# A change to a kernel

A Trainium2 kernel in Tile for eight cores. Each change is traced through the code before it is run; then its result is given, and at the end why.

## The inputs

From the reference program:

~~~python
kernel_name = 'mk_xattn_ffn_d1_seqx_r8_830582'
~~~

The reference program's inputs, by name, type and shape, before any split over the cores:

~~~text
x: bfloat16 [128, 64, 128]
ctx_1024: bfloat16 [128, 64, 128]
L0_xattn_Wq: bfloat16 [128, 128]
L0_xattn_bq: bfloat16 [128]
L0_xattn_Wk: bfloat16 [128, 128]
L0_xattn_bk: bfloat16 [128]
L0_xattn_Wv: bfloat16 [128, 128]
L0_xattn_bv: bfloat16 [128]
L0_xattn_Wo: bfloat16 [128, 128]
L0_xattn_bo: bfloat16 [128]
L0_ffn_weight: bfloat16 [128, 128]
L0_ffn_bias: bfloat16 [128]
L0_ffn_so_conv_w: bfloat16 [32, 4]
L0_ffn_so_conv_b: bfloat16 [32]
L0_ffn_so_gamma: bfloat16 [32]
L0_ffn_so_beta: bfloat16 [32]
L0_ffn_so_lin_w: bfloat16 [128, 32]
L0_ffn_so_lin_b: bfloat16 [128]
L0_ffn_si_conv_w: bfloat16 [32, 4]
L0_ffn_si_conv_b: bfloat16 [32]
L0_ffn_si_gamma: bfloat16 [32]
L0_ffn_si_beta: bfloat16 [32]
L0_ffn_si_lin_w: bfloat16 [128, 32]
L0_ffn_si_lin_b: bfloat16 [128]
~~~

## The kernel

This version passes the check below.

~~~python
import ml_dtypes
import numpy as np
from concourse import mybir
F32 = mybir.dt.float32
BF16 = mybir.dt.bfloat16
ACTF = mybir.ActivationFunctionType
ALU = mybir.AluOpType
AX = mybir.AxisListType
EPS = 1e-5
NEG = -3.0e38
SAFE = 1.0e30
def input_shard_spec():
    return {
        "x": (("core_a", "core_b", "hbm"), None, None),
        "ctx_1024": (("core_a", "core_b", "hbm"), None, None),
    }
def _const_bf16():
    ident = np.eye(128, dtype=np.float32)
    ones_row = np.zeros((128, 128), np.float32)
    ones_row[0] = 1.0
    return np.concatenate([ident, ones_row], axis=1).astype(ml_dtypes.bfloat16)
def _const_f32():
    d = np.arange(128)
    mq = ((d[:, None] // 8) % 4 == np.arange(4)[None, :]).astype(np.float32)
    mb = (d[:, None] // 64 == np.arange(2)[None, :]).astype(np.float32)
    mbr = ((d[:, None] // 32) % 2 == np.arange(2)[None, :]).astype(np.float32)
    m4 = (d[:, None] // 4 == np.arange(32)[None, :]).astype(np.float32)
    return np.concatenate([mq, mb, mbr, m4], axis=1)
def _const_late():
    d = np.arange(128)
    fold = (d[:, None] % 64 == d[None, :] % 64).astype(np.float32) / 16.0
    ident = np.eye(128, dtype=np.float32)
    one = np.ones((128, 128), np.float32)
    epsr = np.tile(np.array([[0.0, EPS / 8.0]], np.float32), (128, 8))
    return np.concatenate([fold, ident, one, epsr], axis=1)
def kernel(tc, ins, outs):
    nc = tc.nc
    x, ctx, out = ins["x"], ins["ctx_1024"], outs[0]
    groups = [list(range(8))]
    d_cb = nc.inline_tensor(_const_bf16(), name="d_cb")
    d_cf = nc.inline_tensor(_const_f32(), name="d_cf")
    d_cl = nc.inline_tensor(_const_late(), name="d_cl")
    PE = nc.tensor
    isq = 1.0 / float(np.sqrt(np.float32(8.0)))
    def row(n):
        return ins[n].rearrange("(o d) -> o d", o=1)
    with (
        tc.sbuf_pool(name="w", bufs=1) as wp,
        tc.sbuf_pool(name="big", bufs=1) as bp,
        tc.sbuf_pool(name="work", bufs=3) as kp,
        tc.psum_pool(name="ps", bufs=2) as pp,
    ):
        x_sb = bp.tile([128, 4, 2, 128], BF16, name="x_sb")
        c_sb = bp.tile([128, 8, 128], BF16, name="c_sb")
        cb = wp.tile([128, 256], BF16, name="cb")
        cf = wp.tile([128, 40], F32, name="cf")
        cl = wp.tile([128, 400], F32, name="cl")
        wq = [wp.tile([128, 128], BF16, name="w_" + n) for n in "qkvo"]
        wff = wp.tile([128, 128], BF16, name="wff")
        lin = wp.tile([128, 2, 2, 32], BF16, name="lin")
        rowsA = wp.tile([3, 128], BF16, name="rowsA")
        rowsB = wp.tile([4, 128], BF16, name="rowsB")
        lrow = wp.tile([1, 512], BF16, name="lrow")
        every = wp.tile([128, 8, 2], F32, name="every")
        gath = bp.tile([128, 3, 8, 256], BF16, name="gath")
        gath3 = bp.tile([64, 2, 8, 256], BF16, name="gath3")
        xv = x.rearrange("(G b) (p tt) d -> G (b p) tt d", G=4, tt=2).rearrange("G p tt d -> p G tt d")
        cv = ctx.rearrange("(T b) k d -> T (b k) d", b=2).rearrange("T p d -> p T d")
        nc.scalar.dma_start(out=cb[:], in_=d_cb[:, :])
        nc.sync.dma_start(out=x_sb[:, 0:2, :, :], in_=xv[:, 0:2, :, :])
        nc.sync.dma_start(out=x_sb[:, 2, :, :], in_=xv[:, 2, :, :])
        nc.sync.dma_start(
            out=x_sb[:, 3, :, :],
            in_=x.rearrange("(G b) s d -> G (b s) d", G=4)[3].rearrange("(tt p) d -> p tt d", tt=2))
        nc.scalar.dma_start(out=c_sb[:, 0:4, :], in_=cv[:, 0:4, :])
        nc.sync.dma_start(out=wq[1][:], in_=ins["L0_xattn_Wk"][:, :])
        nc.sync.dma_start(out=wq[0][:], in_=ins["L0_xattn_Wq"][:, :])
        nc.sync.dma_start(out=cf[:], in_=d_cf[:, :])
        nc.sync.dma_start(out=wq[2][:], in_=ins["L0_xattn_Wv"][:, :])
        g = nc.gpsimd
        for i, n in enumerate(["bq", "bk", "bv"]):
            g.dma_start(out=rowsA[i : i + 1, :], in_=row("L0_xattn_" + n))
        nc.sync.dma_start(out=c_sb[:, 4:8, :], in_=cv[:, 4:8, :])
        nc.sync.dma_start(out=wq[3][:], in_=ins["L0_xattn_Wo"][:, :])
        for i, n in enumerate(["so", "si"]):
            g.dma_start(out=rowsB[0:1, i * 32 : i * 32 + 32], in_=row(f"L0_ffn_{n}_gamma"))
            g.dma_start(out=rowsB[1:2, i * 32 : i * 32 + 32], in_=row(f"L0_ffn_{n}_beta"))
            g.dma_start(out=rowsB[2 + i : 3 + i, :], in_=ins[f"L0_ffn_{n}_conv_w"].rearrange("(o g) f -> o (g f)", o=1))
        nc.sync.dma_start(out=lrow[:, 384:512], in_=row("L0_xattn_bo"))
        nc.sync.dma_start(out=cl[:], in_=d_cl[:, :])
        nc.sync.dma_start(out=wff[:], in_=ins["L0_ffn_weight"][:, :])
        for i, n in enumerate(["so", "si"]):
            nc.sync.dma_start(out=lin[:, 0, i, :], in_=ins[f"L0_ffn_{n}_lin_w"][:, :])
            nc.sync.dma_start(out=lrow[:, i * 128 : i * 128 + 128], in_=row(f"L0_ffn_{n}_lin_b"))
        nc.sync.dma_start(out=lrow[:, 256:384], in_=row("L0_ffn_bias"))
        ident, ones1 = cb[:, 0:128], cb[0:1, 128:256]
        c_mq, c_mb, c_mbr, c_m4 = cf[:, 0:4], cf[:, 4:6], cf[:, 6:8], cf[:, 8:40]
        c_fold, c_idf, c_one1, c_eps = cl[:, 0:128], cl[:, 128:256], cl[0:1, 256:384], cl[0:1, 384:400]
        ET = mybir.EngineType
        with (
            tc.collective(replica_groups=groups, shared_outs=[every[:], gath[:], gath3[:]], sems=6) as cc,
            tc.manual_schedule(engines={ET.PE, ET.DVE, ET.Activation, ET.Pool}),
        ):
            V, A, P = nc.vector, nc.scalar, nc.gpsimd
            A.preload_act_table(ACTF.Sqrt)
            warm = wp.tile([128, 128], BF16, name="warm")
            V.memset(warm[:], 0.0)
            wm_ps = pp.tile([128, 128], F32, name="wm_ps", tag="av")
            def spin(n):
                for _ in range(n):
                    PE.matmul(wm_ps[:], warm[:], warm[:], start=True, stop=True)
            spin(34)
            epsc = wp.tile([128, 1], F32, name="epsc")
            V.memset(epsc[:], EPS)
            onec = wp.tile([128, 1], BF16, name="onec")
            V.memset(onec[:], 1.0)
            half = wp.tile([128, 4], F32, name="half")
            V.memset(half[:], -0.5)
            st1 = bp.tile([128, 8, 6], F32, name="st1")
            mv1 = bp.tile([128, 8, 2], F32, name="mv1")
            rs1 = bp.tile([128, 8], F32, name="rs1")
            ve1 = bp.tile([128, 4], F32, name="ve1")
            xn1 = bp.tile([128, 8, 128], BF16, name="xn1")
            x8 = x_sb[:].rearrange("p a b d -> p (a b) d")
            wT = wp.tile([128, 4, 128], BF16, name="wT")
            ctxT = bp.tile([128, 8, 128], BF16, name="ctxT")
            kT = bp.tile([128, 1024], BF16, name="kT")
            vall = bp.tile([128, 8, 16, 2, 9], BF16, name="vall")
            xnT = bp.tile([128, 8, 128], BF16, name="xnT")
            qT = bp.tile([128, 1024], BF16, name="qT")
            qbd = bp.tile([128, 4, 1024], BF16, name="qbd")
            colsA = wp.tile([128, 3], F32, name="colsA")
            for b2 in range(2):
                P.tensor_copy(
                    vall[:, :, :, b2, 8].rearrange("p a b -> p (a b)"), c_mb[:, b2 : b2 + 1].broadcast_to([128, 128]))
            def stats1(r):
                for i in r:
                    V.bn_stats(st1[:, i, :], x8[:, i, :])
            def aggr1(r):
                for i in r:
                    V.bn_aggr(mv1[:, i, :], st1[:, i, :])
            def apply1(r):
                for i in r:
                    V.tensor_scalar(xn1[:, i, :], x8[:, i, :], mv1[:, i, 0:1], rs1[:, i : i + 1], ALU.subtract, ALU.mult)
            def wtr(i):
                t = pp.tile([128, 128], BF16, name="wT_ps", tag="mm")
                PE.transpose(t[:], wq[i][:], ident)
                return lambda f=A.copy: f(wT[:, i, :], t[:])
            def ctx_tr(hf):
                t = pp.tile([128, 4, 128], BF16, name="t_ps", tag="mm")
                for i in range(4):
                    PE.transpose(t[:, i, :], c_sb[:, hf * 4 + i, :], ident)
                d = ctxT[:, hf * 4 : hf * 4 + 4, :]
                return (lambda: A.copy(d, t[:])) if hf == 0 else (lambda: V.tensor_copy(d, t[:]))
            def x_tr(hf):
                t = pp.tile([128, 4, 128], BF16, name="xt_ps", tag="mm")
                for i in range(4):
                    PE.transpose(t[:, i, :], xn1[:, hf * 4 + i, :], ident)
                return lambda: V.tensor_copy(xnT[:, hf * 4 : hf * 4 + 4, :], t[:])
            def k_proj(hf):
                t = pp.tile([128, 512], F32, name="k_ps", **({"tag": "sc", "bufs": 3} if hf == 0 else {"tag": "mm"}))
                PE.matmul(t[:], wT[:, 1, :], ctxT[:, hf * 4 : hf * 4 + 4, :], start=True, stop=True)
                return lambda: A.activation(kT[:, hf * 512 : hf * 512 + 512], t[:], ACTF.Identity, bias=colsA[:, 1:2])
            def v_proj(hf):
                t = pp.tile([128, 4, 128], F32, name="v_ps", tag="mm")
                for i in range(4):
                    PE.matmul(t[:, i, :], ctxT[:, hf * 4 + i, :], wT[:, 2, :], start=True, stop=True)
                src = t[:].rearrange("p t (h e) -> p t h e", e=8)
                d = vall[:, hf * 4 : hf * 4 + 4, :, :, :]
                return (
                    lambda: A.activation(d[:, :, :, 0, 0:8], src, ACTF.Copy, scale=c_mb[:, 0:1]),
                    (lambda: V.tensor_scalar(d[:, :, :, 1, 0:8], src, c_mb[:, 1:2], None, ALU.mult)) if hf == 0 else
                    (lambda: A.activation(d[:, :, :, 1, 0:8], src, ACTF.Copy, scale=c_mb[:, 1:2])),
                )
            def q_proj(G, n):
                t = pp.tile([128, 256 * n], F32, name="q_ps", **({"tag": "sc", "bufs": 3} if G < 2 else {"tag": "mm"}))
                for i in range(n):
                    src = xnT[:, (G + i) * 2 : (G + i) * 2 + 2, :]
                    PE.matmul(
                        t[:, i * 256 : i * 256 + 256], wT[:, 0, :],
                        src if G + i == 3 else src.rearrange("d t p -> d p t"), start=True, stop=True)
                cs = slice(G * 256, (G + n) * 256)
                def ev():
                    if G == 0:
                        V.tensor_scalar(qT[:, cs], t[:], colsA[:, 0:1], None, ALU.add)
                    else:
                        A.activation(qT[:, cs], t[:], ACTF.Identity, bias=colsA[:, 0:1])
                def mask():
                    for j in range(4):
                        V.tensor_scalar(qbd[:, j, cs], qT[:, cs], c_mq[:, j : j + 1], None, ALU.mult)
                return ev, mask
            oT = bp.tile([128, 4, 256], BF16, name="oT")
            rl4 = bp.tile([128, 4, 32], F32, name="rl4")
            chk = bp.tile([128, 4, 32], BF16, name="chk")
            flag = wp.tile([1, 1], mybir.dt.int32, name="flag")
            xb = bp.tile([128, 4, 2, 128], F32, name="xb")
            x1 = bp.tile([128, 4, 2, 128], F32, name="x1")
            fx = bp.tile([128, 4, 2, 2, 128], BF16, name="fx")
            xn2T = bp.tile([128, 4, 2, 128], BF16, name="xn2T")
            xc_ps = pp.tile([128, 512], F32, name="xc_ps", tag="xc", bufs=1)
            bst = bp.tile([128, 2, 6], F32, name="bst")
            cmat = wp.tile([128, 2, 32], BF16, name="cmat")
            S = {}
            def scores(G, pair):
                for gq in pair:
                    S["sc", G, gq] = pp.tile([128, 512], F32, name="sc", tag="sc", bufs=3)
                for T2 in range(2):
                    for gq in pair:
                        for b2 in range(2):
                            c0 = G * 256 + T2 * 128 + b2 * 64
                            pr = slice(gq * 32, gq * 32 + 32)
                            PE.matmul(
                                S["sc", G, gq][b2 * 64 : b2 * 64 + 64, T2 * 256 : T2 * 256 + 256],
                                kT[pr, c0 : c0 + 64], qbd[pr, :, c0 : c0 + 64],
                                start=True, stop=True, tile_position=(gq * 32, b2 * 64))
            def ex(G, gq):
                pt = kp.tile([128, 2, 4, 64], BF16, name="pt", tag="pt", bufs=6)
                A.activation(pt[:].rearrange("p b c d -> p (b c d)"), S["sc", G, gq][:], ACTF.Exp, scale=isq)
                S["pt", G, gq] = pt
            def avmm(G, pair):
                if pair == QA:
                    S["av", G] = pp.tile([128, 2, 2, 8, 9], F32, name="av", tag="av")
                for T2 in range(2):
                    for j in range(4):
                        for gq in pair:
                            h2, hp = gq // 2, (gq % 2) * 4 + j
                            PE.matmul(
                                S["av", G][h2 * 64 : h2 * 64 + 64, T2, :, hp, :], S["pt", G, gq][:, T2, j, :],
                                vall[:, G * 2 + T2, gq * 4 + j, :, :], start=True, stop=True,
                                tile_position=(0, h2 * 64))
            QA, QB = (0, 2), (1, 3)
            def norm_o(G):
                rl = rl4[:, G, :]
                o = kp.tile([128, 2, 2, 8, 8], BF16, name="o", tag="o")
                avv = S["av", G][:].rearrange("p a b c e -> p (a b c) e")
                V.reciprocal(rl, avv[:, :, 8])
                V.tensor_tensor(
                    o[:].rearrange("p a b c e -> p (a b c) e"), avv[:, :, 0:8],
                    rl.unsqueeze(2).broadcast_to([128, 32, 8]), ALU.mult)
                V.tensor_tensor(chk[:, G, :], rl, avv[:, :, 8], ALU.add)
                S["o", G] = o
            def otr(G):
                oT_ps = pp.tile([128, 256], F32, name="oT_ps", tag="mm")
                for T2 in range(2):
                    for b2 in range(2):
                        for h2 in range(2):
                            c0 = T2 * 128 + b2 * 64
                            PE.matmul(
                                oT_ps[h2 * 64 : h2 * 64 + 64, c0 : c0 + 64],
                                S["o", G][:, T2, b2, :, :].rearrange("p a b -> p (a b)"),
                                ident[:, h2 * 64 : h2 * 64 + 64], start=True, stop=True, tile_position=(0, h2 * 64))
                return lambda: A.copy(oT[:, G, :], oT_ps[:])
            def wo(G):
                t = pp.tile([128, 2, 128], F32, name="wo_ps", tag="mm")
                for tt in range(2):
                    src = oT[:, G, tt * 128 : tt * 128 + 128] if G == 3 else (
                        oT[:, G, :].rearrange("p (a b) -> p a b", b=2)[:, :, tt])
                    PE.matmul(t[:, tt, :], src, wT[:, 3, :], start=True, stop=True)
                return lambda: V.tensor_tensor(x1[:, G, :, :], t[:], xb[:, G, :, :], ALU.add)
            def ln2a(G):
                st = kp.tile([128, 2, 6], F32, name="st2", tag="st2")
                mv = kp.tile([128, 2, 2], F32, name="mv2", tag="mv2")
                ve = kp.tile([128, 2], F32, name="ve2", tag="ve2")
                rs = kp.tile([128, 2], F32, name="rs2", tag="rs2")
                for i in range(2):
                    V.bn_stats(st[:, i, :], x1[:, G, i, :])
                for i in range(2):
                    V.bn_aggr(mv[:, i, :], st[:, i, :])
                V.tensor_scalar(ve[:], mv[:, :, 1], EPS, None, ALU.add)
                P.tensor_tensor(rs[:], ve[:], half[:, 0:2], ALU.pow)
                S["ln2", G] = mv, rs
            def ln2b(G):
                mv, rs = S["ln2", G]
                for i in range(2):
                    V.tensor_scalar(
                        fx[:, G, i, 1, :], x1[:, G, i, :], mv[:, i, 0:1], rs[:, i : i + 1], ALU.subtract, ALU.mult)
            def x2tr(G):
                t = pp.tile([128, 2, 128], BF16, name="x2t_ps", tag="mm")
                for tt in range(2):
                    PE.transpose(t[:, tt, :], fx[:, G, tt, 1, :], ident)
                return lambda: A.copy(xn2T[:, G, :, :], t[:])
            def conv(G):
                hf = G // 2
                hs = slice(hf * 64, hf * 64 + 64)
                cs = slice((G % 2) * 256, (G % 2) * 256 + 256)
                PE.matmul(
                    xc_ps[hs, cs], cmat[:].rearrange("p a b -> p (a b)"),
                    xn2T[:, G, :, :].rearrange("p a b -> p (a b)"), start=True, stop=True, tile_position=(0, hf * 64))
                return lambda: V.bn_stats(bst[hs, G % 2, :], xc_ps[hs, cs])
            stats1(range(0, 4))
            aggr1(range(0, 4))
            A.activation(rs1[:, 0:4], mv1[:, 0:4, 1], ACTF.Sqrt, bias=epsc[:])
            ev_c0 = ctx_tr(0)
            ev_c0()
            stats1(range(4, 6))
            V.reciprocal(rs1[:, 0:4], rs1[:, 0:4])
            e1 = wtr(1)
            e1()
            e0 = wtr(0)
            e0()
            spin(4)
            apply1(range(0, 4))
            stats1(range(6, 8))
            aggr1(range(4, 8))
            A.activation(rs1[:, 4:8], mv1[:, 4:8, 1], ACTF.Sqrt, bias=epsc[:])
            ev_k0 = k_proj(0)
            ev_x0 = x_tr(0)
            ca_ps = pp.tile([128, 3], BF16, name="ca_ps", tag="av")
            PE.transpose(ca_ps[:], rowsA[:], ident[0:3, 0:3])
            ev_x0()
            V.tensor_copy(colsA[:], ca_ps[:])
            ev_k0()
            A.preload_act_table(ACTF.Exp)
            e2 = wtr(2)
            e2(V.tensor_copy)
            spin(6)
            ev_q0, mask0 = q_proj(0, 1)
            ev_q1, mask1 = q_proj(1, 1)
            ev_q0()
            ev_q1()
            mask0()
            va, vb = v_proj(0)
            spin(8)
            e3 = wtr(3)
            e3(V.tensor_copy)
            scores(0, QA)
            ex(0, 0)
            va()
            spin(6)
            scores(0, (1,))
            mask1()
            ev_c1 = ctx_tr(1)
            spin(6)
            V.reciprocal(rs1[:, 4:8], rs1[:, 4:8])
            apply1(range(4, 8))
            ex(0, 2)
            vb()
            ex(0, 1)
            scores(0, (3,))
            spin(4)
            ev_x1 = x_tr(1)
            ev_x1()
            ev_c1()
            bvb = wp.tile([128, 128], BF16, name="bvb")
            P.tensor_copy(bvb[:], colsA[:, 2:3].broadcast_to([128, 128]))
            avmm(0, QA)
            scores(1, QA)
            bo_ps = pp.tile([128, 128], F32, name="bo_ps", tag="mm")
            PE.matmul(bo_ps[:], ones1, lrow[:, 384:512], start=True, stop=False)
            PE.matmul(bo_ps[:], bvb[:], wT[:, 3, :], start=False, stop=True)
            bo2 = wp.tile([128, 128], F32, name="bo2")
            V.tensor_copy(bo2[:], bo_ps[:])
            for G in range(4):
                P.tensor_tensor(
                    xb[:, G, :, :], x_sb[:, G, :, :], bo2[:].unsqueeze(1).broadcast_to([128, 2, 128]), ALU.add)
                if G == 1:
                    P.tensor_copy(rowsB[0:2, 64:128], rowsB[0:2, 0:64])
            ex(0, 3)
            ev_q2, mask2 = q_proj(2, 2)
            avmm(0, QB)
            ex(1, 0)
            scores(1, QB)
            norm_o(0)
            ex(1, 2)
            ev_q2()
            mask2()
            ev_k1 = k_proj(1)
            ex(1, 1)
            avmm(1, QA)
            ev_k1()
            ot = otr(0)
            ex(1, 3)
            va, vb = v_proj(1)
            ot()
            scores(2, QA)
            x1e = wo(0)
            colsB = wp.tile([128, 4], F32, name="colsB")
            x2e = None
            for W in range(2, 5):
                avmm(W - 1, QB)
                if W == 4:
                    norm_o(3)
                x1e()
                ln2a(W - 2)
                if W < 4:
                    ex(W, 0)
                    scores(W, QB)
                if W == 2:
                    va()
                    vb()
                if x2e:
                    x2e()
                    cv = conv(W - 3)
                if W < 4:
                    ex(W, 2)
                    norm_o(W - 1)
                    avmm(W, QA)
                    ex(W, 1)
                if W < 3:
                    scores(W + 1, QA)
                if W < 4:
                    ex(W, 3)
                ot = otr(W - 1)
                ot()
                if x2e:
                    cv()
                else:
                    cb_ps = pp.tile([128, 4], BF16, name="cb_ps", tag="mm")
                    PE.transpose(cb_ps[:], rowsB[:], ident[0:4, 0:4])
                    V.tensor_copy(colsB[:], cb_ps[:])
                ln2b(W - 2)
                x1e = wo(W - 1)
                spin(2)
                x2e = x2tr(W - 2)
                if W == 2:
                    for br in range(2):
                        V.tensor_scalar(cmat[:, br, :], c_m4, colsB[:, 2 + br : 3 + br], None, ALU.mult)
            ck_ps = pp.tile([1, 128], F32, name="ck_ps", tag="av")
            PE.matmul(ck_ps[:], onec[:], chk[:].rearrange("p a b -> p (a b)"), start=True, stop=True)
            cks = wp.tile([1, 1], F32, name="cks")
            V.tensor_reduce(cks[:], ck_ps[:], axis=AX.X, op=ALU.add)
            V.tensor_scalar(flag[:], cks[:], SAFE, None, ALU.is_le)
            safe = nc.values_load(flag[:], engines=[ET.PE, ET.DVE, ET.Activation, ET.Pool], min_val=0, max_val=1)
            x1e()
            ln2a(3)
            x2e()
            cv = conv(2)
            cv()
            ln2b(3)
            x2e = x2tr(3)
            x2e()
            cv = conv(3)
            cv()
            with tc.If(safe == 0, preferred_fallthrough_block=False):
                for G in range(4):
                    for gq in range(4):
                        pr = slice(gq * 32, gq * 32 + 32)
                        s_t = pp.tile([128, 8, 64], F32, name="s_t", tag="sc", bufs=3)
                        for T2 in range(2):
                            for b2 in range(2):
                                c0 = G * 256 + T2 * 128 + b2 * 64
                                for j in range(4):
                                    PE.matmul(
                                        s_t[b2 * 64 : b2 * 64 + 64, T2 * 4 + j, :], qbd[pr, j, c0 : c0 + 64],
                                        kT[pr, c0 : c0 + 64], start=True, stop=True, tile_position=(gq * 32, b2 * 64))
                        rm = kp.tile([128, 8], F32, name="rm", tag="rm")
                        V.tensor_reduce(rm[:], s_t[:], axis=AX.X, op=ALU.max)
                        sd = kp.tile([128, 8, 64], F32, name="sd", tag="sd", bufs=2)
                        V.tensor_tensor(sd[:], s_t[:], rm[:].unsqueeze(2).broadcast_to([128, 8, 64]), ALU.subtract)
                        se = kp.tile([128, 8, 64], BF16, name="se", tag="se", bufs=2)
                        A.activation(se[:], sd[:], ACTF.Exp, scale=isq)
                        e_ps = pp.tile([128, 8, 64], F32, name="e_ps", tag="sc", bufs=3)
                        for i in range(8):
                            for b2 in range(2):
                                PE.matmul(
                                    e_ps[b2 * 64 : b2 * 64 + 64, i, :], se[:, i, :], ident[:, b2 * 64 : b2 * 64 + 64],
                                    start=True, stop=True, tile_position=(0, b2 * 64))
                        pt = kp.tile([128, 2, 4, 64], BF16, name="pt", tag="pt", bufs=6)
                        V.tensor_copy(pt[:].rearrange("p a b c -> p (a b) c"), e_ps[:])
                        S["pt", G, gq] = pt
                    avmm(G, QA)
                    avmm(G, QB)
                    norm_o(G)
                    otr(G)()
                    wo(G)()
                    ln2a(G)
                    ln2b(G)
                    x2tr(G)()
                    conv(G)()
            bmv = kp.tile([128, 2], F32, name="bmv", tag="bmv")
            V.bn_aggr(bmv[:], bst[:].rearrange("p a b -> p (a b)"))
            pay = wp.tile([128, 2], F32, name="pay")
            A.mul(pay[:, 0:1], bmv[:, 0:1], -1.0)
            V.scalar_tensor_tensor(pay[:, 1:2], bmv[:, 0:1], bmv[:, 0:1], bmv[:, 1:2], ALU.mult, ALU.add)
            inc = cc.remote_dma_broadcast_einops(every[:], pay[:], remote_sem=cc.sems[5], repeat="R p f -> S p R f")
            cc.wait_inc(cc.sems[5], inc, acquire=[every[:]])
            A.preload_act_table(ACTF.Gelu)
            P.tensor_copy(lin[:, 1, :, :], lin[:, 0, :, :])
            lt_ps = pp.tile([128, 128], BF16, name="lt_ps", tag="mm")
            PE.transpose(lt_ps[:], lin[:].rearrange("c a b g -> c (a b g)"), ident)
            LIN = wp.tile([128, 2, 128], BF16, name="LIN")
            for br in range(2):
                V.tensor_scalar(LIN[:, br, :], lt_ps[:], c_mbr[:, br : br + 1], None, ALU.mult)
            def full(G):
                fu_ps = pp.tile([128, 2, 128], F32, name="fu_ps", tag="sc", bufs=3)
                for tt in range(2):
                    PE.matmul(fu_ps[:, tt, :], xn2T[:, G, tt, :], wff[:], start=True, stop=True)
                (V.tensor_copy if G == 0 else A.copy)(fx[:, G, :, 0, :], fu_ps[:])
            for G in range(3):
                full(G)
            s_ps = pp.tile([128, 8, 2], F32, name="s_ps", tag="av")
            s2 = s_ps[:].rearrange("p a b -> p (a b)")
            PE.matmul(s2, c_one1, c_eps, start=True, stop=False)
            PE.matmul(s2, c_fold, every[:].rearrange("p a b -> p (a b)"), start=False, stop=True)
            full(3)
            sm = kp.tile([128, 2], F32, name="sm", tag="sm")
            V.tensor_reduce(sm[:], s_ps[:].rearrange("p r s -> p s r"), axis=AX.X, op=ALU.add)
            vv = kp.tile([128, 1], F32, name="vv", tag="vv")
            V.scalar_tensor_tensor(vv[:], sm[:, 0:1], sm[:, 0:1], sm[:, 1:2], ALU.mult, ALU.subtract)
            V.tensor_scalar(vv[:], vv[:], -1.0, EPS, ALU.mult, ALU.max)
            rstd = kp.tile([128, 1], F32, name="rstd", tag="rstd")
            P.tensor_tensor(rstd[:], vv[:], half[:, 0:1], ALU.pow)
            scl = kp.tile([128, 1], F32, name="scl", tag="scl")
            V.tensor_tensor(scl[:], rstd[:], colsB[:, 0:1], ALU.mult)
            shf = kp.tile([128, 1], F32, name="shf", tag="shf")
            V.scalar_tensor_tensor(shf[:], scl[:], sm[:, 0:1], colsB[:, 1:2], ALU.mult, ALU.add)
            xa = bp.tile([128, 512], BF16, name="xa")
            for cs in (slice(0, 128), slice(128, 512)):
                A.activation(xa[:, cs], xc_ps[:, cs], ACTF.Gelu, bias=shf[:], scale=scl[:])
            y = bp.tile([128, 3, 2, 128], BF16, name="y")
            y3 = bp.tile([64, 2, 256], BF16, name="y3")
            ov = out.rearrange("(R G b) (p t) d -> G (b p) R (t d)", R=8, G=4, t=2)
            ov3 = out.rearrange("(R G b) s d -> G R (b s) d", R=8, G=4)[3].rearrange(
                "R (tt p par) d -> tt p R (par d)", tt=2, par=2)
            lgs = bp.tile([128, 8, 2, 128], F32, name="lgs")
            mx = bp.tile([128, 8, 2, 32], F32, name="mx")
            nm = bp.tile([128, 8, 2], F32, name="nm")
            ll = bp.tile([128, 8, 2], F32, name="ll")
            rl = bp.tile([128, 8, 2], F32, name="rl8")
            T = {}
            def logits(t):
                hf = t // 4
                c0 = (t % 4) * 128
                lg = pp.tile([128, 256], F32, name="lg", tag="sc", bufs=3)
                PE.matmul(lg[:], ones1, lrow[:, 0:256], start=True, stop=False)
                PE.matmul(
                    lg[:], xa[hf * 64 : hf * 64 + 64, c0 : c0 + 128],
                    LIN[hf * 64 : hf * 64 + 64, :, :].rearrange("p a b -> p (a b)"),
                    start=False, stop=True, tile_position=(hf * 64, 0))
                d = lgs[:, t, :, :].rearrange("p a b -> p (a b)")
                return (lambda: V.tensor_copy(d, lg[:])) if t == 0 else (lambda: A.copy(d, lg[:]))
            def vmax(t, r):
                for br in (1, 0):
                    V.max(mx[:, t, br, r * 8 : r * 8 + 8], lgs[:, t, br, :] if r == 0 else T["wk", t, br][:])
            def vrep(t, r):
                for br in (1, 0):
                    if r == 0:
                        T["wk", t, br] = kp.tile([128, 128], F32, name="wk", tag="wk", bufs=4)
                    wk = T["wk", t, br]
                    V.match_replace(
                        wk[:], mx[:, t, br, r * 8 : r * 8 + 8], lgs[:, t, br, :] if r == 0 else wk[:], NEG)
            def exps(t):
                A.mul(nm[:, t, :], mx[:, t, :, 0], -1.0)
                e = kp.tile([128, 2, 128], F32, name="e", tag="e")
                for br in (1, 0):
                    A.activation(
                        e[:, br, :], lgs[:, t, br, :], ACTF.Exp, bias=nm[:, t, br : br + 1],
                        accum_out=ll[:, t, br : br + 1])
                T["e", t] = e
            def efm(t):
                ef = kp.tile([128, 2, 128], F32, name="ef", tag="ef")
                P.tensor_tensor(ef[:], T["e", t][:], fx[:, t // 2, t % 2, :, :], ALU.mult)
                T["ef", t] = ef
            def diag(t):
                dg = kp.tile([128, 2, 128], BF16, name="dg", tag="dg")
                for br in (1, 0):
                    A.mul(dg[:, br, :], ident, rl[:, t, br : br + 1])
                T["dg", t] = dg
            def gate_pool(t):
                gm = kp.tile([128, 2, 128], BF16, name="gm", tag="gm")
                mk = kp.tile([128, 2, 128], F32, name="mk", tag="mk")
                for br in (1, 0):
                    P.tensor_scalar(mk[:, br, :], lgs[:, t, br, :], mx[:, t, br, 31:32], None, ALU.is_ge)
                if t == 6:
                    efm(7)
                P.tensor_tensor(gm[:], mk[:], T["ef", t][:], ALU.mult)
                T["gm", t] = gm
            def gate_dve(t, br):
                if br == 1:
                    T["gm", t] = kp.tile([128, 2, 128], BF16, name="gm", tag="gm")
                V.scalar_tensor_tensor(
                    T["gm", t][:, br, :], lgs[:, t, br, :], mx[:, t, br, 31:32], T["ef", t][:, br, :],
                    ALU.is_ge, ALU.mult)
            def fin(t):
                G, tt = t // 2, t % 2
                gm, dg = T["gm", t], T["dg", t]
                last = G == 3
                y_ps = pp.tile([64, 2, 128] if last else [128, 1, 128], F32, name="y_ps", tag="mm")
                xt_ps = pp.tile([128, 128], F32, name="xst_ps", tag="av")
                def acc(lhsT, rhs, start=False, stop=False):
                    for par in range(2 if last else 1):
                        w = lhsT.rearrange("p (a b) -> p a b", b=2)[:, :, par] if last else lhsT
                        PE.matmul(y_ps[:, par, :], w, rhs, start=start, stop=stop and (par == 1 or not last))
                if last:
                    for par in range(2):
                        sl = lambda m: m.rearrange("p (a b) -> p a b", b=2)[:, :, par]
                        PE.matmul(y_ps[:, par, :], sl(c_idf), x1[:, G, tt, :], start=par == 0, stop=False)
                        PE.matmul(y_ps[:, par, :], sl(ones1), lrow[:, 256:384], start=False, stop=False)
                else:
                    acc(c_idf, x1[:, G, tt, :], start=True)
                    acc(ones1, lrow[:, 256:384])
                PE.matmul(xt_ps[:], gm[:, 1, :], dg[:, 1, :], start=True, stop=True)
                xsT = kp.tile([128, 128], BF16, name="xsT", tag="xsT")
                A.copy(xsT[:], xt_ps[:])
                if last:
                    acc(xsT[:], wff[:])
                    if t == 7:
                        vmax7so()
                    acc(dg[:, 0, :], gm[:, 0, :], stop=True)
                    return lambda: A.copy(y3[:, tt, :].rearrange("p (a b) -> p a b", a=2), y_ps[:])
                acc(dg[:, 0, :], gm[:, 0, :])
                acc(xsT[:], wff[:], stop=True)
                return lambda: A.copy(y[:, G, tt, :], y_ps[:, 0, :])
            def send(G):
                inc = cc.remote_dma_broadcast_einops(
                    gath[:, G, :, :], y[:, G, :, :].rearrange("p a b -> p (a b)"), remote_sem=cc.sems[G],
                    repeat="R p f -> S p R f")
                cc.wait_inc(cc.sems[G], inc, acquire=[gath[:, G, :, :]])
                nc.sync.dma_start(out=ov[G], in_=gath[:, G, :, :])
            def send3(tt):
                inc = cc.remote_dma_broadcast_einops(
                    gath3[:, tt, :, :], y3[:, tt, :], remote_sem=cc.sems[3 + tt], repeat="R p f -> S p R f")
                cc.wait_inc(cc.sems[3 + tt], inc, acquire=[gath3[:, tt, :, :]])
                nc.sync.dma_start(out=ov3[tt], in_=gath3[:, tt, :, :])
            cp0 = logits(0)
            cp0()
            cp1 = logits(1)
            cp1()
            A.preload_act_table(ACTF.Exp)
            for t in range(8):
                vmax(t, 0)
                exps(t)
                vrep(t, 0)
                vmax(t, 1)
                if t + 2 < 8:
                    logits(t + 2)()
                if t > 0:
                    gate_pool(t - 1)
                    yev = fin(t - 1)
                if t < 7:
                    efm(t)
                vrep(t, 1)
                vmax(t, 2)
                vrep(t, 2)
                V.reciprocal(rl[:, t, :], ll[:, t, :])
                diag(t)
                if t > 0:
                    yev()
                    if t == 7:
                        send3(0)
                    elif t % 2 == 0:
                        send(t // 2 - 1)
                if t < 7:
                    vmax(t, 3)
            V.max(mx[:, 7, 1, 24:32], T["wk", 7, 1][:])
            gate_dve(7, 1)
            def vmax7so():
                V.max(mx[:, 7, 0, 24:32], T["wk", 7, 0][:])
                gate_dve(7, 0)
            fin(7)()
            send3(1)
~~~

## The check

Each version is built for the chip and then run in the instruction-level simulator with its race detector on. The run must end, and the outputs must be finite and agree with the reference within bounds. A version can fail by a data race, a semaphore race, a deadlock, NaN or inf, wrong values, a read of memory that it has not written, or a refusal by the build. The simulator fills memory that was never written with NaN and refuses most reads of bytes that still belong to an earlier tile. Tile gives a tile its slot at its first write; tiles of one tag take their slots in the order in which the code first writes them, while other ready work may be reordered; a deadlock over slots is found when the kernel is built.

## Change 1, to the kernel above

~~~diff
--- before.py
+++ after.py
@@ -106,9 +106,9 @@
             warm = wp.tile([128, 128], BF16, name="warm")
             V.memset(warm[:], 0.0)
             wm_ps = pp.tile([128, 128], F32, name="wm_ps", tag="av")
-            def spin(n):
+            def spin(n, t=wm_ps):
                 for _ in range(n):
-                    PE.matmul(wm_ps[:], warm[:], warm[:], start=True, stop=True)
+                    PE.matmul(t[:], warm[:], warm[:], start=True, stop=True)
             spin(34)
             epsc = wp.tile([128, 1], F32, name="epsc")
             V.memset(epsc[:], EPS)
@@ -185,12 +185,15 @@
                         V.tensor_scalar(qT[:, cs], t[:], colsA[:, 0:1], None, ALU.add)
                     else:
                         A.activation(qT[:, cs], t[:], ACTF.Identity, bias=colsA[:, 0:1])
-                def mask():
-                    for j in range(4):
-                        V.tensor_scalar(qbd[:, j, cs], qT[:, cs], c_mq[:, j : j + 1], None, ALU.mult)
+                def mask(eng, js, g):
+                    gs = slice(g * 256, g * 256 + 256)
+                    for j in js:
+                        eng.tensor_scalar(qbd[:, j, gs], qT[:, gs], c_mq[:, j : j + 1], None, ALU.mult)
                 return ev, mask
             oT = bp.tile([128, 4, 256], BF16, name="oT")
             rl4 = bp.tile([128, 4, 32], F32, name="rl4")
+            mv2 = bp.tile([128, 4, 2, 2], F32, name="mv2")
+            rs2 = bp.tile([128, 4, 2], F32, name="rs2")
             chk = bp.tile([128, 4, 32], BF16, name="chk")
             flag = wp.tile([1, 1], mybir.dt.int32, name="flag")
             xb = bp.tile([128, 4, 2, 128], F32, name="xb")
@@ -259,18 +262,17 @@
                 return lambda: V.tensor_tensor(x1[:, G, :, :], t[:], xb[:, G, :, :], ALU.add)
             def ln2a(G):
                 st = kp.tile([128, 2, 6], F32, name="st2", tag="st2")
-                mv = kp.tile([128, 2, 2], F32, name="mv2", tag="mv2")
+                mv = mv2[:, G, :, :]
                 ve = kp.tile([128, 2], F32, name="ve2", tag="ve2")
-                rs = kp.tile([128, 2], F32, name="rs2", tag="rs2")
+                rs = rs2[:, G, :]
                 for i in range(2):
                     V.bn_stats(st[:, i, :], x1[:, G, i, :])
                 for i in range(2):
                     V.bn_aggr(mv[:, i, :], st[:, i, :])
                 V.tensor_scalar(ve[:], mv[:, :, 1], EPS, None, ALU.add)
-                P.tensor_tensor(rs[:], ve[:], half[:, 0:2], ALU.pow)
-                S["ln2", G] = mv, rs
+                P.tensor_tensor(rs, ve[:], half[:, 0:2], ALU.pow)
             def ln2b(G):
-                mv, rs = S["ln2", G]
+                mv, rs = mv2[:, G, :, :], rs2[:, G, :]
                 for i in range(2):
                     V.tensor_scalar(
                         fx[:, G, i, 1, :], x1[:, G, i, :], mv[:, i, 0:1], rs[:, i : i + 1], ALU.subtract, ALU.mult)
@@ -318,7 +320,7 @@
             ev_q1, mask1 = q_proj(1, 1)
             ev_q0()
             ev_q1()
-            mask0()
+            mask0(V, range(4), 0)
             va, vb = v_proj(0)
             spin(8)
             e3 = wtr(3)
@@ -326,111 +328,122 @@
             scores(0, QA)
             ex(0, 0)
             va()
-            spin(6)
             scores(0, (1,))
-            mask1()
-            ev_c1 = ctx_tr(1)
-            spin(6)
             V.reciprocal(rs1[:, 4:8], rs1[:, 4:8])
             apply1(range(4, 8))
+            mask1(V, range(4), 1)
+            spin(6)
+            ev_x1 = x_tr(1)
             ex(0, 2)
+            scores(0, (3,))
+            ev_c1 = ctx_tr(1)
+            ev_x1()
             vb()
             ex(0, 1)
-            scores(0, (3,))
-            spin(4)
-            ev_x1 = x_tr(1)
-            ev_x1()
+            ev_q2, mask2 = q_proj(2, 2)
             ev_c1()
+            scores(1, (0,))
+            ev_q2()
+            ex(0, 3)
+            scores(1, (2,))
+            avmm(0, QA)
+            mask2(V, range(4), 2)
             bvb = wp.tile([128, 128], BF16, name="bvb")
             P.tensor_copy(bvb[:], colsA[:, 2:3].broadcast_to([128, 128]))
-            avmm(0, QA)
-            scores(1, QA)
+            mask2(P, (0, 1), 3)
+            ev_k1 = k_proj(1)
+            ex(1, 0)
+            scores(1, (1,))
+            avmm(0, QB)
+            ev_k1()
+            norm_o(0)
+            ex(1, 2)
+            scores(1, (3,))
+            va, vb = v_proj(1)
+            avmm(1, QA)
             bo_ps = pp.tile([128, 128], F32, name="bo_ps", tag="mm")
             PE.matmul(bo_ps[:], ones1, lrow[:, 384:512], start=True, stop=False)
             PE.matmul(bo_ps[:], bvb[:], wT[:, 3, :], start=False, stop=True)
             bo2 = wp.tile([128, 128], F32, name="bo2")
             V.tensor_copy(bo2[:], bo_ps[:])
+            ex(1, 1)
+            scores(2, (0,))
+            va()
+            vb()
+            mask2(V, (2, 3), 3)
             for G in range(4):
                 P.tensor_tensor(
                     xb[:, G, :, :], x_sb[:, G, :, :], bo2[:].unsqueeze(1).broadcast_to([128, 2, 128]), ALU.add)
-                if G == 1:
+                if G == 0:
                     P.tensor_copy(rowsB[0:2, 64:128], rowsB[0:2, 0:64])
-            ex(0, 3)
-            ev_q2, mask2 = q_proj(2, 2)
-            avmm(0, QB)
-            ex(1, 0)
-            scores(1, QB)
-            norm_o(0)
-            ex(1, 2)
-            ev_q2()
-            mask2()
-            ev_k1 = k_proj(1)
-            ex(1, 1)
-            avmm(1, QA)
-            ev_k1()
             ot = otr(0)
             ex(1, 3)
-            va, vb = v_proj(1)
+            scores(2, (2,))
+            avmm(1, QB)
             ot()
-            scores(2, QA)
+            ex(2, 0)
+            scores(2, (1,))
+            norm_o(1)
             x1e = wo(0)
+            x1e()
+            ln2a(0)
+            ex(2, 2)
+            scores(2, (3,))
+            avmm(2, QA)
+            ot = otr(1)
+            ex(2, 1)
+            scores(3, (0,))
+            ot()
+            cb_ps = pp.tile([128, 4], BF16, name="cb_ps", tag="mm")
+            PE.transpose(cb_ps[:], rowsB[:], ident[0:4, 0:4])
             colsB = wp.tile([128, 4], F32, name="colsB")
-            x2e = None
-            for W in range(2, 5):
-                avmm(W - 1, QB)
-                if W == 4:
-                    norm_o(3)
-                x1e()
-                ln2a(W - 2)
-                if W < 4:
-                    ex(W, 0)
-                    scores(W, QB)
-                if W == 2:
-                    va()
-                    vb()
-                if x2e:
-                    x2e()
-                    cv = conv(W - 3)
-                if W < 4:
-                    ex(W, 2)
-                    norm_o(W - 1)
-                    avmm(W, QA)
-                    ex(W, 1)
-                if W < 3:
-                    scores(W + 1, QA)
-                if W < 4:
-                    ex(W, 3)
-                ot = otr(W - 1)
-                ot()
-                if x2e:
-                    cv()
-                else:
-                    cb_ps = pp.tile([128, 4], BF16, name="cb_ps", tag="mm")
-                    PE.transpose(cb_ps[:], rowsB[:], ident[0:4, 0:4])
-                    V.tensor_copy(colsB[:], cb_ps[:])
-                ln2b(W - 2)
-                x1e = wo(W - 1)
-                spin(2)
-                x2e = x2tr(W - 2)
-                if W == 2:
-                    for br in range(2):
-                        V.tensor_scalar(cmat[:, br, :], c_m4, colsB[:, 2 + br : 3 + br], None, ALU.mult)
+            V.tensor_copy(colsB[:], cb_ps[:])
+            ex(2, 3)
+            scores(3, (2,))
+            ln2b(0)
+            avmm(2, QB)
+            x1e = wo(1)
+            ex(3, 0)
+            scores(3, (1,))
+            norm_o(2)
+            x1e()
+            ln2a(1)
+            for br in range(2):
+                V.tensor_scalar(cmat[:, br, :], c_m4, colsB[:, 2 + br : 3 + br], None, ALU.mult)
+            ex(3, 2)
+            scores(3, (3,))
+            x2e = x2tr(0)
+            avmm(3, QA)
+            ot = otr(2)
+            ex(3, 1)
+            x2e()
+            ot()
+            ln2b(1)
+            ex(3, 3)
+            cv = conv(0)
+            cv()
+            avmm(3, QB)
+            norm_o(3)
+            x1e = wo(2)
+            x1e()
+            spin(4)
+            x2e = x2tr(1)
+            x2e()
+            ot = otr(3)
             ck_ps = pp.tile([1, 128], F32, name="ck_ps", tag="av")
             PE.matmul(ck_ps[:], onec[:], chk[:].rearrange("p a b -> p (a b)"), start=True, stop=True)
+            ot()
+            ln2a(2)
+            cv = conv(1)
             cks = wp.tile([1, 1], F32, name="cks")
             V.tensor_reduce(cks[:], ck_ps[:], axis=AX.X, op=ALU.add)
             V.tensor_scalar(flag[:], cks[:], SAFE, None, ALU.is_le)
-            safe = nc.values_load(flag[:], engines=[ET.PE, ET.DVE, ET.Activation, ET.Pool], min_val=0, max_val=1)
+            spin(4)
+            x1e = wo(3)
             x1e()
             ln2a(3)
-            x2e()
-            cv = conv(2)
             cv()
-            ln2b(3)
-            x2e = x2tr(3)
-            x2e()
-            cv = conv(3)
-            cv()
+            safe = nc.values_load(flag[:], engines=[ET.PE, ET.DVE, ET.Activation, ET.Pool], min_val=0, max_val=1)
             with tc.If(safe == 0, preferred_fallthrough_block=False):
                 for G in range(4):
                     for gq in range(4):
@@ -464,9 +477,22 @@
                     otr(G)()
                     wo(G)()
                     ln2a(G)
-                    ln2b(G)
-                    x2tr(G)()
-                    conv(G)()
+                    if G < 2:
+                        ln2b(G)
+                        x2tr(G)()
+                        conv(G)()
+            ln2b(2)
+            wm2_ps = pp.tile([128, 128], F32, name="wm_ps", tag="av")
+            spin(2, wm2_ps)
+            x2e = x2tr(2)
+            x2e()
+            ln2b(3)
+            cv = conv(2)
+            x2e = x2tr(3)
+            x2e()
+            cv()
+            cv = conv(3)
+            cv()
             bmv = kp.tile([128, 2], F32, name="bmv", tag="bmv")
             V.bn_aggr(bmv[:], bst[:].rearrange("p a b -> p (a b)"))
             pay = wp.tile([128, 2], F32, name="pay")
~~~

### Trace

Step 1. Hunks in order.
- `spin(n, t=wm_ps)`: a target parameter; tag "av".
- `mask(eng, js, g)`: engine, j list and 256-column group become arguments; touches `qT`, `qbd`, `c_mq`.
- `mv2`, `rs2`: new single tiles in `bp`, indexed by G; tags "mv2" and "rs2" leave `kp`.
- `ln2a`/`ln2b`: use those slices in place of `S["ln2", G]`.
- `mask0(V, range(4), 0)`: new call form.
- The large hunk: a fresh hand order of scores, exp, projections, masks, otr, wo, ln2, conv; tags "mm" (2), "sc" (3), "av" (2), "xc" (1), "pt" (6). `values_load` moves behind the `x1e()` of `wo(3)` and `ln2a(3)`.
- In the If: ln2b, x2tr, conv only for G < 2. After it: `ln2b(2)`, `wm2_ps`, x2tr and conv for 2 and 3.

Step 2. `spin` default. `wm_ps` is assigned the line before the `def`, so the default binds. The only other target is `wm2_ps`, [128,128] F32, 512 bytes, one bank. Closed.

Step 3. Mask coverage of `qbd`. G=0: V, j 0..3, columns 0:256. G=1: `mask1(V, range(4), 1)`, 256:512. G=2: `mask2(V, range(4), 2)`, 512:768. G=3: `mask2(P, (0, 1), 3)` and `mask2(V, (2, 3), 3)`, 768:1024. All 16 blocks are written once. `qT[:, 512:1024]` comes from `ev_q2` on ScalarE, emitted before all three mask2 calls. `scores(2, (0,))` follows the first mask2, and `scores(3, (0,))` follows both halves of G=3. The Pool form reads and writes bf16 in SBUF with an fp32 [P,1] scalar; no PSUM operand, which the Trainium skill's GPSIMD page forbids. The kernel already issues `P.tensor_scalar` with `mx[..., 31:32]`. Legal.

Step 4. `mv2`/`rs2`. 64 and 32 bytes per partition; two small kp tags go. `bn_aggr` writes each `mv2[:, G, i, :]`, the pow writes `rs2[:, G, :]`, and every `ln2b(G)` comes after `ln2a(G)`: 0, 1, 2, 3 in turn. `mv[:, :, 1]` has shape [128,2], matching `ve` and `half[:, 0:2]`. Nothing is read before it is written.

Step 5. Tag "mm", live tiles in code order. ctx_tr(0), wtr(1), wtr(0), x_tr(0), wtr(2) are each evacuated before another pair forms. `v_proj(0)`: {v0}; `wtr(3)` then `e3`: {v0}. `x_tr(1)`: {v0, x1}. Then `ctx_tr(1)` is written while `ev_x1()` and `vb()` still stand below it: a third tile for two slots. Does this lock? The first transpose of `ctx_tr(1)` holds PE until a slot is free. VectorE's order is reciprocal, apply1, mask1, ev_x1, vb, ev_c1. `ev_x1` needs only `x_tr(1)`, which lies before `ctx_tr(1)` on PE, with `scores(0, (3,))` between them. The reciprocal needs the early Sqrt on ScalarE, apply1 needs SBUF only, and mask1 needs `ev_q1`, all upstream. So `ev_x1` runs, x1 is released, and PE proceeds. A slot is taken at first write and other engines' ready work goes on, so there is no cycle.

Step 6. Does `scores(0, (3,))` block before that? Tag "sc": k0, q0, q1 are evacuated by ev_k0, ev_q0, ev_q1; then (0,0), (0,2), (0,1) fill three slots. (0,3) needs `ex(0, 0)`, emitted earlier on ScalarE and dependent on scores(0, QA) only. It flows.

Step 7. "mm" onwards. `q_proj(2, 2)`: {v0, c1} after ev_x1, and vb is already emitted, so {c1, q2}. ev_c1, ev_q2: empty. k1, ev_k1: empty. v1 then bo_ps: two; `V.tensor_copy(bo2...)` leaves {v1}; va and vb (ScalarE for hf=1) empty it. otr(0)/ot, wo(0)/x1e, otr(1)/ot, cb_ps/colsB, wo(1)/x1e follow. x2tr(0) with otr(2): two, both evacuated. wo(2)/x1e, x2tr(1)/x2e, otr(3)/ot, wo(3)/x1e. Never a third again, and none is live at the If.

Step 8. "sc" onwards. A middle trip: ex(1,0) precedes scores(1,(1,)), giving {(1,2), (1,1)}; ex(1,2) precedes scores(1,(3,)), giving {(1,1), (1,3)}; ex(1,1) precedes scores(2,(0,)). The last: ex(3,0), (3,1); ex(3,2), (3,3); ex(3,1), ex(3,3). At most three are live. Each "pt" use has its avmm emitted within six exps.

Step 9. "av". `wm_ps` stays live to the final `spin(4)` after `ck_ps`, so only one slot turns: ca_ps, av0, av1, av2, av3, ck_ps. Is each earlier reader ahead? `norm_o(0)` precedes `avmm(1, QA)`; norm_o(1) precedes avmm(2, QA); norm_o(2) precedes avmm(3, QA); norm_o(3) precedes `ck_ps`. Yes. The last spin writes `wm_ps`, not `ck_ps`. After the If, `wm2_ps` and `s_ps` have both slots.

Step 10. Operands of attention. avmm(0, QA) follows va, vb, ex(0,0) and ex(0,2). avmm(1, ..) uses `vall` T 2..3 from v_proj(0). avmm(2, QA) uses T 4..5, written by the hf=1 va and vb above. `kT[:, 512:]` is written by ev_k1 before scores(2, (0,)). ctxT 4..7 is written by ev_c1 before k_proj(1). The single-gq score calls use one row tile per `sc` tile, and a later tile in the same bank waits for the `ex` that read the earlier one, so the PSUM page's row-tile collision does not arise.

Step 11. Small columns. `rowsB[0:2, 64:128]` is copied by Pool at G == 0, before the cb_ps transpose. colsB precedes cmat, and cmat precedes `conv(0)`. `bvb` precedes the bo matmul; bo2 precedes xb; xb precedes x1e of wo(0). Could Pool and VectorE lock? ln2b(0) awaits the pow, behind the xb adds, which await bo2 issued earlier on VectorE. No cycle.

Step 12. `xc_ps` and the If. conv(0) and conv(1) fill partitions 0:64, columns 0:256 and 256:512; conv(2) and conv(3) fill 64:128 after the If. A later start=True clears written bits, not data, per the PSUM page, and each region is a single-matmul group. If the branch is taken, x1, mv2, rs2 for 2 and 3 are rewritten by wo and ln2a, and the later ln2b uses them; 0 and 1 are redone inside. All four `bst` parts are therefore present for `bn_aggr` on both paths. `flag` is written before `values_load`, and norm_o(3) fills `chk[:, 3, :]` before the ck matmul. Fallthrough values match the former dataflow.

Step 13. Collective code and semaphores are untouched; `pay` still follows bst. Weighing: no stale read, missing mask or slot cycle was found. The riskiest new access is the first write of `ctx_tr(1)` into a full "mm" tag. It is closed by `ev_x1()`, whose producer x_tr(1) sits ahead on PE and whose VectorE predecessors need nothing later. What remains is a builder that refuses such an order, listed as a deadlock. The forecast is a pass.

Verdict before the run: it passes the check (chance of passing: 83 in 100).

### Result

The version passed the check.

## Why change 1 passed

A near version deadlocked:

~~~text
concourse.bass_interp.DeadlockException: Deadlock detected!
Tile av_943 (needed by I-774, BassTileConditionalBlock from kernel.py::447) is waiting for a slot of tag 'av' (without tag= or offset=, a tile's tag is its name) of pool 'ps' (bufs=2); only 1 of that tag's slots is held (by wm_ps_159), but this control-flow block can't start until as many are free as its body uses.
If the tiles on a line above must be live at the same time, raise bufs= for their tag or give some of them another tag.
Core 0, ins I-1699, InstTensorScalarPtr from kernel.py::277 deadlocked waiting for instruction I-1463, InstTensorTensor from kernel.py::262 to complete in instruction I-1699
[cut]
~~~

From that version to this one:

~~~diff
--- before.py
+++ after.py
@@ -107,7 +107,7 @@
             V.memset(warm[:], 0.0)
             wm_ps = pp.tile([128, 128], F32, name="wm_ps", tag="av")
-            def spin(n):
+            def spin(n, t=wm_ps):
                 for _ in range(n):
-                    PE.matmul(wm_ps[:], warm[:], warm[:], start=True, stop=True)
+                    PE.matmul(t[:], warm[:], warm[:], start=True, stop=True)
             spin(34)
             epsc = wp.tile([128, 1], F32, name="epsc")
@@ -483,5 +483,6 @@
                         conv(G)()
             ln2b(2)
-            spin(2)
+            wm2_ps = pp.tile([128, 128], F32, name="wm_ps", tag="av")
+            spin(2, wm2_ps)
             x2e = x2tr(2)
             x2e()
~~~

The place most likely to break is the `tc.If` body, which allocates tag 'av' tiles through `avmm`. That tag has `bufs=2`, and `wm_ps` holds one of the slots.

The rule comes from the near version's message: a "control-flow block can't start until as many are free as its body uses". In that version `spin(2)` after the If still writes `wm_ps`, so its slot stays held across the block. The message says exactly this: `av_943`, needed by the BassTileConditionalBlock, waits while "only 1 of that tag's slots is held (by wm_ps_159)". One free slot was not enough for the body.

This version adds `wm2_ps = pp.tile(...)` and calls `spin(2, wm2_ps)`. The last write of `wm_ps` is then the `spin(4)` before the If, so its slot can be released and the block can start. The parameter `t=wm_ps` in `spin` makes the second target possible.

The second line of the message, I-1699 waiting for I-1463, is likely `ln2b`'s `V.tensor_scalar` waiting for the `x1` add of `wo` in the block that never starts. The cycle is found while building, so nothing of the near version reaches a chip.

The trace in hindsight. The forecast was right, but its stated main risk was not the near fault. Step 9 came closest: it says `wm_ps` stays live "to the final `spin(4)`" and that "After the If, `wm2_ps` and `s_ps` have both slots". Both are true, but it never counts the 'av' slots that the If body needs at entry. Step 7 makes such an entry check for "mm" only.

Step 13 names `ctx_tr(1)` as the riskiest access; its order does hold, and the pass settles that doubt and its remaining doubt about a builder refusal. The real closing lines are `spin(2, wm2_ps)` and the new tile.

To carry over. When a tile is used both before and after a `tc.If` whose body allocates the same tag, count the slots free at block entry: a tile still live across the If counts against the body. Where `manual_schedule` keeps the written order and the body needs every slot of that tag, warm-up targets written on both sides of the block, but not in it, call for separate tiles, or, as the message offers, another tag, or enough more bufs that as many slots are free as the body uses.
